# A change to a kernel

A Trainium2 kernel in raw Bass. Each change is traced through the code before it is run; then its result is given, and at the end why.

## The inputs

From the reference program:

~~~python
kernel_name = 'mk_xattn_ffn_d2_seqx_r8_b9f777'
~~~

The reference program's inputs, by name, type and shape:

~~~text
x: float32 [4, 256, 128]
ctx_1024: float32 [4, 256, 128]
L0_xattn_w_cq: float32 [128]
L0_xattn_b_cq: float32 []
L0_xattn_w_c: float32 [128]
L0_xattn_b_c: float32 []
L0_xattn_w_q: float32 [128]
L0_xattn_b_q: float32 []
L0_xattn_W_l: float32 [128, 512]
L0_xattn_b_l: float32 [128]
L0_ffn_Wg: float32 [128, 8]
L0_ffn_W1: float32 [8, 128, 256]
L0_ffn_W2: float32 [8, 128, 256]
L0_ffn_W3: float32 [8, 256, 128]
L1_xattn_W_q: float32 [128, 128]
L1_xattn_W_k: float32 [128, 128]
L1_xattn_W_v: float32 [128, 128]
L1_xattn_W_o: float32 [128, 128]
L1_xattn_b_o: float32 [128]
L1_ffn_kernel: bfloat16 [128, 128]
L1_ffn_input_scale: float32 [1]
L1_ffn_kernel_scale: float32 [1]
L1_ffn_bias: bfloat16 [128]
~~~

## The kernel

This version passes the check below. Parts that the changes do not touch are left out, as marked.

~~~python
import concourse.bass as bass
from concourse import mybir
from contextlib import ExitStack
P = 128
BATCH, SEQ = 4, 256
TOK = BATCH * SEQ
NT = TOK // P
TPB = SEQ // P
HALF = TOK // 2
TPH = NT // 2
E, HID = 8, 256
HB = HID // P
HALVES = ((0, TPH), (TPH, NT))
CHUNKS = ((0, TPH), (TPH, NT - TPB), (NT - TPB, NT))
ORDER = (0, 2, 1)
# ... lines 16 to 18 left out
G = HEADS // HPG
GROUPS = G * BATCH
QUAD = 32
COPIES = 4
SHIFT_ROW = COPIES - 1
ROTATION = 3
TURNED_AT = (2 * G - 1, 3 * G - 1, 4 * G - 1)
WARM_UP = 4
EPS = 1e-5
ATT_SCALE = HD ** -0.5
# ... lines 29 to 35 stand in the diff
    bf16, fp16 = mybir.dt.bfloat16, mybir.dt.float16
    i32, u32 = mybir.dt.int32, mybir.dt.uint32
    ALU = mybir.AluOpType
    ACT = mybir.ActivationFunctionType
    AX = mybir.AxisListType
    stack = ExitStack()
    with stack:
# ... lines 43 to 46 left out
        def plain(ap):
            return ap.bitcast(fp32)
        const = sb("const", [P, N_CONST])
        small = sb("small", [P, N_SMALL])
        ident = const[:, C_ID:C_ID + P]
        ident16 = sb("ident16", [P, P], bf16)
        expo = sb("expo", [P, NT])
        wl = sb("wl", [P, 4, P])
        bl = sb("bl", [P, P])
        wg = sb("wg", [P, E])
        wgs = sb("wgs", [P, 2, E], r32)
# ... lines 58 to 61 left out
        wq = sb("wq", [P, P])
        wk = sb("wk", [P, P])
        wv = sb("wv", [P, P])
        wo = sb("wo", [P, P])
        bo = sb("bo", [P, P])
        fk = sb("fk", [P, P], bf16)
        fb = sb("fb", [P, P], bf16)
        xs = sb("xs", [P, NT, P])
        xn = sb("xn", [P, NT, P])
        xT = sb("xT", [P, 2, TOK], r32)
        ctx = sb("ctx", [P, NT, P])
        ctxT = sb("ctxT", [P, TOK])
# ... lines 74 to 77 left out
        cT = sb("cT", [P, TOK])
        cpT = sb("cpT", [P, TOK])
        att = sb("att", [P, NT, SEQ])
# ... lines 81 to 83 left out
        nmax = sb("nmax", [P, NT])
        rsum = sb("rsum", [P, NT])
        rinv = sb("rinv", [P, NT])
        bsum = sb("bsum", [P, 2])
        cv = sb("cv", [P, NT])
        cw = sb("cw", [P, NT])
        bnmax = sb("bnmax", [BATCH, 1])
        bden = sb("bden", [BATCH, 2])
        bcol = sb("bcol", [P, TPB, BATCH])
        q2c = sb("q2c", [P, BATCH])
        w14 = sb("w14", [P, BATCH, P])
# ... lines 95 to 99 left out
        spare = sb("spare", [P, 1])
# ... lines 101 to 103 left out
        brow, bnorm = rwb[0:BATCH, 1, 0:SEQ], rwb[0:BATCH, 1, SEQ:2 * SEQ]
# ... lines 105 to 129 left out
        rs = sb("rs", [P, 3])
# ... lines 131 to 137 left out
        kq = sb("kq", [P, P], bf16)
        kovf = sb("kovf", [P, P], fp16)
        kv, kr = bl[:, :], rwb[:, 0, P:2 * P]
        res = cT[:, :].rearrange("p (t d) -> p t d", t=NT)
        lone = {i: stack.enter_context(nc.psum_tensor(f"bank{i}", [P, 512], fp32)) for i in (0, 1, 2, 7)}
# ... lines 143 to 148 stand in the diff
        def turning(m):
            return (2 - m) % ROTATION
        def score_bank(m, r):
            if m == 0 and r < HPG - 1:
                return 6
            return (turning(m) - (0, 1, 0, 2)[r]) % ROTATION
        def turn_bank(b, t):
            return 2 * t if b == BATCH - 1 else 7
        def output_bank(m):
            return m - (GROUPS - 2) if m >= GROUPS - 2 else 7
        def y_bank(n):
# ... lines 160 to 168 stand in the diff
           y_ps y_w y_out y_scaled y_added x3T_ps x3T_s q_ps q_hi q_lo bo_added
          s1_ps s1_max mT_ps qa_s s2_ps p_s v_s pv_ps o_ev oT_ps den_s ao_s aoT_ps aoT_ev wo_ps x3_s
          rs_s kv_s kovf_s fv_s q_s ovf_s f_s r_s r_pool nmr_s xq_s fT_ps fT_ev f_ps y_s
          yz_s out_s""".split()
        S = {n: sem(n) for n in names}
        block = stack.enter_context(nc.Block())
        @block.sync
        def _(sp):
# ... lines 177 to 189 stand in the diff
                    sp.dma_start(out[c:P:COPIES, g, :], plain(x[g * QUAD:(g + 1) * QUAD, n, cols]))\
                        .then_inc(S[f"staged{g}"], 16)
            sp.wait_ge(S["w12_hi"], E)
            sp.wait_ge(S["w12_lo"], E)
            sp.dma_start(kstage[SHIFT_ROW:P:COPIES, :, :], fixed_d).then_inc(S["fixed"], 16)
            sp.wait_ge(S["k_hi"], 1)
            sp.wait_ge(S["k_lo"], 1)
            for g in range(G):
                copied(kstage, kx, g, (0, 0, 1), slice(0, TOK))
            sp.wait_ge(S["q_hi"], 1)
            sp.wait_ge(S["q_lo"], 1)
            sp.wait_ge(S["kst_s"], G)
            for g in range(G):
                copied(qstage[0], qx, g, (0, 1, 0), slice(0, HALF))
            sp.wait_ge(S["y_ps"], UNITS)
            sp.dma_start(qstage[1][SHIFT_ROW:P:COPIES, :, :], fixed_d[:, :, 0:HALF]).then_inc(S["fixed"], 16)
            sp.wait_ge(S["q_hi"], 2)
            sp.wait_ge(S["q_lo"], 2)
            sp.wait_ge(S["qst_s"], G)
# ... lines 209 to 215 left out
        def _(pool):
            pool.memset(expo[:, :], -0.5)
            pool.memset(negm[:, :, :, :], 0.0)
            pool.memset(vones[:, :, :, :], 0.0).then_inc(S["v_zero"], 1)
            pool.wait_ge(S["v_zero"], 1)
            pool.memset(vones[:, :, :, HD:HD + 1], 1.0).then_inc(S["setup"], 1)
            def inverse_deviation(n, part, span):
                tiles = slice(*span)
                pool.wait_ge(S["var_s"], 2 * (n - 1) + part + 1)
                pool.tensor_tensor(rstd[:, tiles], vpe[:, tiles], expo[:, tiles], ALU.pow).then_inc(S["rstd_s"], 1)
                pool.wait_ge(S["rstd_s"], 2 * (n - 1) + part + 1)
            pool.wait_ge(S["setup"], 1)
            for h in range(2):
                inverse_deviation(1, h, HALVES[h])
            pool.wait_ge(S["ld_bl"], 16)
            for h in range(2):
                tiles = slice(*HALVES[h])
                pool.wait_ge(S["ln1"], HALVES[h][1])
# ... lines 234 to 254 stand in the diff
                pool.tensor_scalar(nmr[:, tiles], mv[:, tiles, 0], -1.0, None, ALU.mult).then_inc(S["nm3"], 1)
                pool.wait_ge(S["nm3"], part + 1)
                pool.tensor_tensor(nmr[:, tiles], nmr[:, tiles], rstd[:, tiles], ALU.mult).then_inc(S["mr3"], 1)
                pool.wait_ge(S["mr3"], part + 1)
            pool.wait_ge(S["k_hi"], 1)
            pool.tensor_tensor(kx[:, 1, :], kraw[:, :], plain(kx[:, 0, :]), ALU.subtract).then_inc(S["k_lo"], 1)
            deviation_and_shift(0)
            def stacked(g, to, stage, count, done):
                pool.wait_ge(S[f"staged{g}"], 16 * (COPIES - 1) * count)
                pool.tensor_copy(to, stage[:, g, :]).then_inc(S[done], 1)
            pool.wait_ge(S["fixed"], 16)
            for g in range(G):
                stacked(g, kst[:, g, :], kstage, 1, "kst_s")
            pool.wait_ge(S["uv_ps"], HB * (E + G))
            for g in range(G):
                stacked(g, qst[:, g, 0:HALF], qstage[0], 2, "qst_s")
            def values(b, first):
                if not first:
                    pool.wait_ge(S["pv_ps"], G * b)
                pool.wait_ge(S["v_ev"], 2)
                src = vall[:, TPB * b:TPB * (b + 1), :]
                pool.tensor_copy(vones[:, :, :, 0:HD], src.rearrange("p t (h d) -> p t h d", h=HEADS))\
                    .then_inc(S["v_s"], 1)
                pool.wait_ge(S["v_s"], b + 1)
            def add_bias(h):
                tiles = slice(*HALVES[h])
# ... lines 281 to 285 left out
            def weigh_copied(n):
                e, k = n % E, (n - LAST) % 2
                tiles = slice(*HALVES[n // E])
# ... lines 289 to 304 left out
            pool.wait_ge(S["fixed"], 2 * 16)
# ... lines 306 to 313 left out
            pool.tensor_tensor(fq[:, cols], fv[:, cols], fe[:, cols], ALU.add).then_inc(S["r_pool"], 1)
            inverse_deviation(4, 2, CHUNKS[2])
        @block.scalar
        def _(act):
            act.dma_start(const[:, :], const_d).then_inc(S["ld_const"], 16)
            act.dma_start(small[:, :], small_d).then_inc(S["ld_small"], 16)
            act.dma_start(wc, wc_d).then_inc(S["ld_wc"], 16)
            act.dma_start(bl[:, :], bl_d).then_inc(S["ld_bl"], 16)
            act.dma_start(wg[:, :], wg_d).then_inc(S["ld_wg"], 16)
# ... lines 323 to 339 stand in the diff
                    act.copy(w12[:, e, 0, :], w12raw[:, e, :]).then_inc(S["w12_hi"], 1)
            def turned(b):
                act.wait_ge(S["aT_ps"], b + 1)
                act.copy(attT[:, b, :, :], bk[2 + b][:, :]).then_inc(S["aT_ev2"], 1)
# ... lines 344 to 384 stand in the diff
            def normed_hi(h):
                act.wait_ge(S["xT_ps"], h + 1)
                act.copy(xT[:, 0, h * HALF:(h + 1) * HALF], bk[4 + h][:, :]).then_inc(S["xT_hi"], 1)
            def keys_out(h):
# ... lines 389 to 400 stand in the diff
                    act.activation(silus[:, k, :], bk[2 * k][:, :], ACT.Silu).then_inc(S["silu_s"], 1)
            def third_scaled(t):
                act.wait_ge(S["mr3"], t // TPH + 1)
                act.activation(xn[:, t, :], xs[:, t, :], ACT.Identity, scale=rstd[:, t:t + 1],
                               bias=nmr[:, t:t + 1]).then_inc(S["ln3"], 1)
            def logits_out(h):
                act.wait_ge(S["logitT_ps"], h + 1)
                act.copy(logitT[:, h * HALF:(h + 1) * HALF], bk[6][0:E, :]).then_inc(S["logitT_ev"], 1)
            def gap_tanh(h):
                tiles = slice(*HALVES[h])
                act.wait_ge(S["gap_s"], h + 1)
                act.activation(gap[:, 1, tiles], gap[:, 0, tiles], ACT.Tanh, scale=0.5).then_inc(S["gap_tanh"], 1)
# ... lines 413 to 416 left out
            def queries_hi(h):
                act.wait_ge(S["q_ps"], h + 1)
                act.copy(qx[:, 0, h * HALF:(h + 1) * HALF], bk[7][:, :]).then_inc(S["q_hi"], 1)
# ... lines 420 to 441 left out
            def act_group(m):
# ... lines 443 to 456 left out
                if m == 2:
                    for t in range(*HALVES[1]):
                        third_scaled(t)
                if m >= 2:
                    o_copy(m - 1)
# ... lines 462 to 475 stand in the diff
                    for t in range(*HALVES[0]):
                        third_scaled(t)
                if n == E + 3:
                    third_turned(0, TPH, 6, 0)
            act.activation(spare[:, :], const[:, C_ZERO:C_ZERO + 1], ACT.Exp)
# ... lines 481 to 483 left out
            def chunk_norm(c):
                act.wait_ge(S["nmr_s"], 1)
                for t in range(*CHUNKS[c]):
                    act.activation(f16[:, t * P:(t + 1) * P], xs[:, t, :], ACT.Identity, scale=rstd[:, t:t + 1],
                                   bias=nmr[:, t:t + 1]).then_inc(S["ln4_act"], 1)
            def chunk_v(c):
                cols = slice(CHUNKS[c][0] * P, CHUNKS[c][1] * P)
                if c == 1:
                    act.wait_ge(S["ln4_act"], TPB)
                else:
                    act.wait_ge(S["ln4"], TPH + TPB * (c // 2))
# ... lines 495 to 504 left out
            def chunk_scaled(c):
                cols = slice(CHUNKS[c][0] * P, CHUNKS[c][1] * P)
                act.wait_ge(S["f_ps"], ORDER.index(c) + 1)
                act.activation(yb[:, cols], bk[3 + c][:, 0:(CHUNKS[c][1] - CHUNKS[c][0]) * P], ACT.Copy,
                               scale=rs[:, 2:3]).then_inc(S["y_s"], 1)
# ... lines 510 to 525 left out
        def _(dve):
            def moments(n, span, ready):
# ... lines 528 to 532 left out
                for t in range(*span):
                    dve.wait_ge(S["stats_s"], NT * (n - 1) + t + 1)
                    dve.bn_aggr(mv[:, t, :], stats[:, t, :]).then_inc(S["mean_s"], 1)
                variance(n, span)
            def variance(n, span):
                dve.wait_ge(S["mean_s"], NT * (n - 1) + span[1])
                dve.tensor_scalar(vpe[:, slice(*span)], mv[:, slice(*span), 1], EPS, None, ALU.add)\
                    .then_inc(S["var_s"], 1)
            def scaled(n, part, span, out=xn):
                dve.wait_ge(S["mean_s"], NT * (n - 1) + span[1])
                dve.wait_ge(S["rstd_s"], 2 * (n - 1) + part + 1)
                for t in range(*span):
                    dve.tensor_scalar(out[:, t, :], xs[:, t, :], mv[:, t, 0:1], rstd[:, t:t + 1],
                                      ALU.subtract, ALU.mult).then_inc(S[f"ln{n}"], 1)
            def norm(n, ready):
                for h in range(2):
                    moments(n, HALVES[h], ready)
# ... lines 550 to 558 stand in the diff
                                  AX.X, ALU.max, negate=True).then_inc(S["s_max"], 1)
            def inverse_sum(b):
# ... lines 561 to 568 stand in the diff
                for t in tiles:
                    dve.tensor_tensor_reduce(ccT[:, t * P:(t + 1) * P], xn[:, t, :], wc, 1.0, 0.0, ALU.mult, ALU.add,
                                             cw[:, t:t + 1]).then_inc(S["cw_s"], 1)
# ... lines 572 to 610 stand in the diff
                    .then_inc(S["f_s"], 1)
                dve.wait_ge(S["f_s"], base + 1)
                dve.tensor_scalar(e, e, 2.0 ** -6, 1.5 * 2.0 ** 20, ALU.max, ALU.mult).then_inc(S["f_s"], 1)
                dve.wait_ge(S["f_s"], base + 2)
            def round_to_power(v, e, q, base):
                dve.tensor_tensor(q, v, e, ALU.add).then_inc(S["r_s"], 1)
                dve.wait_ge(S["r_s"], base + 1)
                dve.tensor_tensor(q, q, e, ALU.subtract).then_inc(S["q_s"], 1)
            def overflowed(dst, q, ovf, q_s, q_count, ovf_s, count):
                dve.wait_ge(S[q_s], q_count)
                dve.wait_ge(S[ovf_s], count)
                dve.scalar_tensor_tensor(dst, ovf, 0.0, q, ALU.mult, ALU.add).then_inc(S["xq_s"], 1)
            def product(h):
# ... lines 624 to 643 stand in the diff
                                  bk[4 + h][:, :].rearrange("p (t d) -> p t d", t=TPH), ALU.add)\
                    .then_inc(S["z_add"], 1)
            def added_moments(h):
                moments(2, HALVES[h], lambda t: dve.wait_ge(S["z_add"], h + 1))
            def normed_lo(h):
                cols = slice(h * HALF, (h + 1) * HALF)
# ... lines 650 to 663 stand in the diff
                dve.tensor_copy(logit[:, tiles, :], bk[7][:, 0:TPH * E].rearrange("p (t e) -> p t e", t=TPH))\
                    .then_inc(S["logit_ev"], 1)
                dve.wait_ge(S["logit_ev"], h + 1)
                for t in range(*HALVES[h]):
                    dve.max(top[:, t, :], logit[:, t, :]).then_inc(S["top_s"], 1)
                dve.wait_ge(S["top_s"], TPH * (h + 1))
                dve.tensor_copy(leader, top[:, tiles, 0]).then_inc(S["route_s"], 1)
# ... lines 671 to 673 left out
            def routing(h):
                tiles = slice(*HALVES[h])
# ... lines 676 to 679 left out
                dve.tensor_copy(topf, topi[:, tiles, 0:2]).then_inc(S["route_s"], 1)
# ... lines 681 to 731 left out
            def maxima(m, *pieces):
                for r in pieces:
# ... lines 734 to 736 left out
                    c0 = SHIFT_ROW + QUAD * r
# ... lines 738 to 747 left out
            def normalise(b, t):
                bank = bk[turn_bank(b, t)]
# ... lines 750 to 762 left out
            def dve_group(m):
# ... lines 764 to 783 left out
                if m == GROUPS - 1:
                    moments(4, CHUNKS[0], lambda t: dve.wait_ge(S["x3_s"], t // TPB + 1))
                    add_attention(b - 1, slice(TPB * (b - 1), TPB * b))
# ... lines 787 to 796 stand in the diff
                if n == UNITS - 2:
                    dve.wait_ge(S["setup"], 1)
                if n >= UNITS - 2:
# ... lines 800 to 808 left out
            def chunk_out(c):
                cols = slice(CHUNKS[c][0] * P, CHUNKS[c][1] * P)
                tiles = slice(*CHUNKS[c])
# ... lines 812 to 819 left out
            def shift(c):
                tiles = slice(*CHUNKS[c])
# ... lines 822 to 831 left out
                    dve.tensor_tensor(fq[:, cols], fq[:, cols], fe[:, cols], ALU.subtract).then_inc(S["q_s"], 1)
                else:
                    round_to_power(fv[:, cols], fe[:, cols], fq[:, cols], ORDER.index(c))
            def chunk_overflowed(c):
                cols = slice(CHUNKS[c][0] * P, CHUNKS[c][1] * P)
                count = ORDER.index(c) + 1
# ... lines 838 to 859 left out
        def _(pe):
# ... lines 861 to 863 left out
                return pe.matmul(out, w[1], x[0], start=False, stop=stop)
            def turn(ln, out, bank, h):
                for t in range(TPH):
# ... lines 867 to 875 stand in the diff
            pe.wait_ge(S["setup"], 1)
            for _ in range(WARM_UP):
                pe.matmul(bk[7][:, 0:SEQ], negm[:, 0, 0, :], negm[:, 1, :, :].rearrange("p t c -> p (t c)"),
# ... lines 879 to 893 stand in the diff
                        ins = pe.transpose(bk[2 + b][:, q * SEQ + t * P:q * SEQ + (t + 1) * P],
# ... lines 895 to 945 stand in the diff
                    tile = h * TPH + t
                    out = bk[4 + h][:, t * P:(t + 1) * P]
                    cols = slice(tile * P, (tile + 1) * P)
                    pe.matmul(out, c2qT[:, cols], wl[:, 1, :], start=t == 0, stop=False)
                    pe.matmul(out, ccT[:, cols], wl[:, 2, :], start=False, stop=False)
            def contexted(h):
                for t in range(TPH):
                    tile = h * TPH + t
                    pe.wait_ge(S["w14_s"], tile // TPB + 1)
# ... lines 955 to 981 stand in the diff
                    pe.wait_ge(S["logitT_ev"], 1)
                cols = slice(h * HALF, (h + 1) * HALF)
                ins = three(bk[6][0:E, :], (wgs[:, 0, :], wgs[:, 1, :]), (xT[:, 0, cols], xT[:, 1, cols]), True, True)
# ... lines 985 to 994 left out
            def up(n, blocks=range(HB)):
                h, e = n // E, n % E
                pe.wait_ge(S["w12_lo"], e + 1)
                cols = slice(h * HALF, (h + 1) * HALF)
                x = (xT[:, 0, cols], xT[:, 1, cols])
                for k in blocks:
                    if n == 0 and k == 1:
                        pe.wait_ge(S["k_out"], 2)
                    for w, used in enumerate(("silu_s", "hid_s")):
                        if n > 0:
                            pe.wait_ge(S[used], HB * (n - 1) + k + 1)
                        c0 = w * HID + k * P
                        ins = three(bk[2 * k + w][:, :], (w12[:, e, 0, c0:c0 + P], w12[:, e, 1, c0:c0 + P]),
                                    x, True, True)
                    ins.then_inc(S["uv_ps"], 1)
            def down(n):
# ... lines 1011 to 1019 left out
                for t in range(TPH):
                    rows = slice(t * P, (t + 1) * P)
# ... lines 1022 to 1029 left out
            def scores(m, r):
# ... lines 1031 to 1046 left out
                rows, c0 = slice(QUAD * r, QUAD * (r + 1)), b * SEQ
# ... lines 1048 to 1059 left out
            def shifted_scores(m):
# ... lines 1061 to 1064 left out
                g, c0 = m % G, m // G * SEQ
                for t in range(TPB):
                    for j in range(HPG):
                        if m > 0 and t == 0 and j % 2 == 0:
                            pe.wait_ge(S["p_s"], 2 * (m - 1) + j // 2 + 1)
                        rows = slice(QUAD * j, QUAD * (j + 1))
# ... lines 1071 to 1074 left out
            def outputs(m):
                bank = output_bank(m)
# ... lines 1077 to 1129 left out
            def pe_group(m):
# ... lines 1131 to 1153 left out
                    bank7_free(m)
                    outputs(m - 1)
                if final:
                    output_layer(BATCH - 2)
# ... lines 1158 to 1169 stand in the diff
                up(n)
                if n == 4:
                    logits_turned(1)
                if n == UNITS - 5:
                    turn("ln3", "x3T_ps", 6, 0)
# ... lines 1175 to 1204 left out
            def chunk_turn(c):
                pe.wait_ge(S["xq_s"], ORDER.index(c) + 2)
                for t in range(*CHUNKS[c]):
                    c0 = (t - CHUNKS[c][0]) * P // 2
# ... lines 1209 to 1211 left out
            def chunk_product(c):
                pe.wait_ge(S["fT_ev"], ORDER.index(c) + 1)
                for t in range(*CHUNKS[c]):
                    c0 = (t - CHUNKS[c][0]) * P
# ... lines 1216 to 1225 left out
def kernel(**inputs):
# ... lines 1227 to 1231 left out
    def rows(v):
        return np.ascontiguousarray(np.broadcast_to(v.reshape(1, -1), (P, v.size)))
    def tiles(v):
        return np.ascontiguousarray(v.reshape(NT, P, P).transpose(1, 0, 2))
    fixed = np.zeros((QUAD, G, TOK), np.float32)
    fixed[::HD] = 1.0
    const = np.zeros((P, N_CONST), np.float32)
    const[:, C_IOTA:C_IOTA + E] = np.arange(E)
    const[:, C_ID:C_ID + P] = np.eye(P)
# ... lines 1241 to 1247 stand in the diff
        "wl": np.ascontiguousarray(a["L0_xattn_W_l"].T.reshape(4, P, P).transpose(1, 0, 2)),
        "bl": rows(a["L0_xattn_b_l"]), "wg": a["L0_ffn_Wg"],
        "w12": np.ascontiguousarray(np.concatenate([a["L0_ffn_W1"], a["L0_ffn_W2"]], axis=2).transpose(1, 0, 2)),
        "w3": np.ascontiguousarray(a["L0_ffn_W3"].reshape(E, HB, P, P).transpose(2, 0, 1, 3).reshape(P, E, HB * P)),
        "wq": a["L1_xattn_W_q"], "wk": a["L1_xattn_W_k"], "wv": a["L1_xattn_W_v"], "wo": a["L1_xattn_W_o"],
        "bo": rows(a["L1_xattn_b_o"]), "fixed": fixed, "fk": a["L1_ffn_kernel"], "fb": rows(a["L1_ffn_bias"]),
# ... lines 1254 to 1261 left out
~~~

## The check

Each version is built for the chip and then run in the instruction-level simulator with its race detector on. The run must end, and the outputs must be finite and agree with the reference within bounds. A version can fail by a data race, a semaphore race, a deadlock, NaN or inf, wrong values, a read of memory that it has not written, or a refusal by the build. The simulator fills memory that was never written with NaN and refuses most reads of bytes that still belong to an earlier tile.

## Change 1, to the kernel above

~~~diff
--- before.py
+++ after.py
@@ -29,7 +29,7 @@
 C_IOTA, C_ID = 0, E
 C_ZERO = C_IOTA
 N_CONST = C_ID + P
-S_WCQ, S_WQ, S_B, S_SIN, S_SK, N_SMALL = 0, 1, 2, 5, 6, 7
+S_WCQ, S_WQ, S_B, S_SIN, S_SK, S_WC, N_SMALL = 0, 1, 2, 5, 6, 7, 8
 def build(nc, x_d, ctx_d, ctxT_d, small_d, wc_d, const_d, wl_d, bl_d, wg_d, w12_d, w3_d,
           wq_d, wk_d, wv_d, wo_d, bo_d, fixed_d, fk_d, fb_d, out_d):
     fp32, r32 = mybir.dt.float32, mybir.dt.float32r
@@ -143,6 +143,7 @@
         pair = [stack.enter_context(nc.psum_tensor(f"banks{i}{i + 1}", [P, 1024], fp32)) for i in (3, 5)]
         bk = [lone[i] if i in lone else pair[(i - 3) // 2][:, 512 * ((i - 3) % 2):512 * ((i - 3) % 2 + 1)]
               for i in range(8)]
+        dots = bk[7][:, 24:24 + TPH]
         leader = bk[7][:, 64:64 + TPH]
         topf, shares = (bk[7][:, c0:c0 + 2 * TPH].rearrange("p (t r) -> p t r", r=2) for c0 in (72, 80))
         second = bk[7][:, P:P + TPH * E].rearrange("p (t e) -> p t e", t=TPH)
@@ -160,9 +161,9 @@
             return 7 if n >= UNITS - 2 else 4 + n % 2
         LAST = UNITS - 3
         names = """
-          ld_x0 ld_x1 ld_ctx ld_const ld_small ld_wc ld_fk ld_bl ld_wl ld_wg ld_w12 ld_w3 ld_att stored setup ident16_s v_zero w12_hi w12_lo k_ps k_out k_hi k_lo fixed staged0 staged1 staged2 staged3 kst_s qst_s
+          ld_x0 ld_x1 ld_ctx ld_ctxT ld_const ld_small ld_wc ld_fk ld_bl ld_wl ld_wg ld_w12 ld_w3 ld_att stored setup ident16_s v_zero w12_hi w12_lo k_ps k_out k_hi k_lo fixed staged0 staged1 staged2 staged3 kst_s qst_s
           wg_hi wg_lo v_ps v_ev bl_added stats_s var_s mean_s rstd_s ln1     ln2
-            nm3 mr3 ln3     ln4 ln4_act cT_ps cT_ev cT_ev2 cpT_ev cw_s wl0_ps s_ps s_max s_exp s_rinv s_norm s_norm2 aT_ps
+            nm3 mr3 ln3     ln4 ln4_act cT_ps cT_ev cpT_ev cpT_ev2 cw_s wl0_ps s_ps s_max s_exp s_rinv s_norm aT_ps
           aT_ev aT_ev2 c2q_ps c2q_ev cc_ev bsum_s cv_s row_ps row_max row_exp row_inv row_norm bcol_ps bcol_ev q2c_ps q2c_ev
           w14_s z_ps z_add xT_ps xT_hi xT_lo logitT_ps logitT_ev logit_ps logit_ev top_s topi_s gap_s gap_tanh
           route_s uv_ps silu_s hid_s
@@ -177,13 +178,17 @@
             for h in range(2):
                 tiles = slice(*HALVES[h])
                 sp.dma_start(xs[:, tiles, :], x_d[:, tiles, :]).then_inc(S[f"ld_x{h}"], 16)
-            sp.dma_start(ctxT[:, :], ctxT_d).then_inc(S["ld_ctx"], 16)
+            sp.dma_start(ctxT[:, :], ctxT_d).then_inc(S["ld_ctxT"], 16)
             sp.dma_start(ctx[:, :, :], ctx_d).then_inc(S["ld_ctx"], 16)
             sp.dma_start(wl[:, :, :], wl_d).then_inc(S["ld_wl"], 16)
+            for dst, src in ((wq[:, :], wq_d), (wk[:, :], wk_d), (wv[:, :], wv_d), (wo[:, :], wo_d), (bo[:, :], bo_d),
+                             (fb[:, :], fb_d)):
+                sp.dma_start(dst, src).then_inc(S["ld_att"], 16)
             sp.wait_ge(S["ld_x1"], 16)
             sp.wait_ge(S["ld_const"], 16)
             sp.dma_start(w12raw, w12_d).then_inc(S["ld_w12"], 16)
-            sp.wait_ge(S["ld_ctx"], 32)
+            sp.wait_ge(S["ld_ctxT"], 16)
+            sp.wait_ge(S["ld_ctx"], 16)
             sp.dma_start(w3raw, w3_d).then_inc(S["ld_w3"], 16)
             def copied(out, x, g, parts, cols):
                 for c, n in enumerate(parts):
@@ -234,21 +239,16 @@
                 pool.tensor_tensor(xs[:, tiles, :], xs[:, tiles, :],
                                    bl[:, :].unsqueeze(1).broadcast_to([P, TPH, P]), ALU.add)\
                     .then_inc(S["bl_added"], 1)
-            for b in range(BATCH):
-                t = TPB * b + 1
-                pool.wait_ge(S["s_rinv"], b + 1)
-                pool.tensor_tensor(att[:, t, :], att[:, t, :], rinv[:, t:t + 1].broadcast_to([P, SEQ]), ALU.mult)\
-                    .then_inc(S["s_norm2"], 1)
             def w12_lo(*experts):
                 for e in experts:
                     pool.wait_ge(S["w12_hi"], e + 1)
                     pool.tensor_tensor(w12[:, e, 1, :], w12raw[:, e, :], plain(w12[:, e, 0, :]), ALU.subtract)\
                         .then_inc(S["w12_lo"], 1)
-            w12_lo(0, 1, 2, 3, 4)
+            w12_lo(0, 1, 2)
             for h in range(2):
                 inverse_deviation(2, h, HALVES[h])
             pool.wait_ge(S["ln2"], NT)
-            w12_lo(5, 6, 7)
+            w12_lo(3, 4, 5, 6, 7)
             def deviation_and_shift(part):
                 tiles = slice(*HALVES[part])
                 inverse_deviation(3, part, HALVES[part])
@@ -323,17 +323,14 @@
             act.dma_start(fk[:, :], fk_d).then_inc(S["ld_fk"], 16)
             act.wait_ge(S["ld_const"], 16)
             act.copy(ident16[:, :], ident).then_inc(S["ident16_s"], 1)
-            for dst, src in ((wq[:, :], wq_d), (wk[:, :], wk_d), (wv[:, :], wv_d), (wo[:, :], wo_d), (bo[:, :], bo_d),
-                             (fb[:, :], fb_d)):
-                act.dma_start(dst, src).then_inc(S["ld_att"], 16)
             act.wait_ge(S["ld_small"], 16)
-            for h in range(2):
-                cols = slice(h * HALF, (h + 1) * HALF)
-                act.wait_ge(S["cT_ps"], h + 1)
-                act.activation(cpT[:, cols], bk[h][:, :], ACT.Identity, scale=small[:, S_WCQ:S_WCQ + 1],
-                               bias=small[:, S_WQ:S_WQ + 1]).then_inc(S["cpT_ev"], 1)
-                if h == 0:
-                    act.copy(cT[:, cols], bk[h][:, :]).then_inc(S["cT_ev"], 1)
+            act.wait_ge(S["cT_ps"], 1)
+            act.activation(cpT[:, 0:HALF], bk[0][:, :], ACT.Identity, scale=small[:, S_WCQ:S_WCQ + 1],
+                           bias=small[:, S_WQ:S_WQ + 1]).then_inc(S["cpT_ev"], 1)
+            def keep(h):
+                if h == 1:
+                    act.wait_ge(S["cpT_ev2"], 1)
+                act.copy(cT[:, h * HALF:(h + 1) * HALF], bk[h][:, :]).then_inc(S["cT_ev"], 1)
             def w12_hi(*experts):
                 act.wait_ge(S["ld_w12"], 16)
                 for e in experts:
@@ -344,41 +341,34 @@
             def query_context(h):
                 act.wait_ge(S["c2q_ps"], h + 1)
                 act.copy(c2qT[:, h * HALF:(h + 1) * HALF], bk[h][:, :]).then_inc(S["c2q_ev"], 1)
-            for t in range(NT):
-                act.wait_ge(S["s_max"], t // TPB + 1)
-                c0 = (t % TPB) * SEQ
-                act.activation(att[:, t, :], bk[2 + t // TPB][:, c0:c0 + SEQ], ACT.Exp,
-                               bias=nmax[:, t:t + 1], accum_out=rsum[:, t:t + 1]).then_inc(S["s_exp"], 1)
+            def weights(*tiles):
+                for t in tiles:
+                    act.wait_ge(S["s_max"], t // TPB + 1)
+                    c0 = (t % TPB) * SEQ
+                    act.activation(att[:, t, :], bk[2 + t // TPB][:, c0:c0 + SEQ], ACT.Exp,
+                                   bias=nmax[:, t:t + 1], accum_out=rsum[:, t:t + 1]).then_inc(S["s_exp"], 1)
+            keep(0)
+            weights(0, 1, 2, 3)
+            keep(1)
+            weights(4, 5, 6)
+            act.wait_ge(S["row_max"], 1)
+            act.activation(brow, bk[6][0:BATCH, 0:SEQ], ACT.Exp, bias=bnmax[:, :], accum_out=bden[:, 0:1])\
+                .then_inc(S["row_exp"], 1)
+            weights(7)
+            w12_hi(0)
+            query_context(0)
+            turned(2)
             act.wait_ge(S["ld_fk"], 16)
             act.wait_ge(S["rs_s"], 2)
             act.wait_ge(S["bl_added"], 2)
             act.activation(kv, fk[:, :], ACT.Copy, scale=rs[:, 1:2]).then_inc(S["kv_s"], 1)
-            turned(1)
-            w12_hi(0)
-            turned(2)
-            query_context(0)
-            act.wait_ge(S["row_max"], 1)
-            act.activation(brow, bk[6][0:BATCH, 0:SEQ], ACT.Exp, bias=bnmax[:, :], accum_out=bden[:, 0:1])\
-                .then_inc(S["row_exp"], 1)
+            w12_hi(1)
             turned(3)
-            act.wait_ge(S["row_inv"], 1)
-            act.activation(bnorm, brow, ACT.Copy, scale=bden[:, 1:2]).then_inc(S["row_norm"], 1)
-            w12_hi(1)
-            act.wait_ge(S["bcol_ps"], 1)
-            act.copy(bcol[:, :, :], bk[7][:, 0:TPB * BATCH].rearrange("p (t b) -> p t b", t=TPB))\
-                .then_inc(S["bcol_ev"], 1)
-            query_context(1)
+            act.activation(spare[:, :], const[:, C_ZERO:C_ZERO + 1], ACT.Silu)
+            w12_hi(2)
             act.wait_ge(S["ld_wg"], 16)
             act.copy(wgs[:, 0, :], wg[:, :]).then_inc(S["wg_hi"], 1)
-            w12_hi(2)
-            act.wait_ge(S["q2c_ps"], 1)
-            act.copy(q2c[:, :], bk[7][:, 16:16 + BATCH]).then_inc(S["q2c_ev"], 1)
-            w12_hi(3, 4, 5)
-            act.wait_ge(S["q_s"], 1)
-            act.activation(kovf[:, :], kr, ACT.Copy, scale=144.0).then_inc(S["kovf_s"], 1)
-            w12_hi(6, 7)
-            act.activation(spare[:, :], const[:, C_ZERO:C_ZERO + 1], ACT.Silu)
-            act.wait_ge(S["ld_att"], 6 * 16)
+            query_context(1)
             def values_out(h):
                 act.wait_ge(S["v_ps"], h + 1)
                 act.copy(vall[:, h * TPH:(h + 1) * TPH, :], bk[6 + h][:, :]).then_inc(S["v_ev"], 1)
@@ -389,12 +379,10 @@
                 act.wait_ge(S["k_ps"], h + 1)
                 act.copy(kraw[:, h * HALF:(h + 1) * HALF], bk[2 + h][:, :]).then_inc(S["k_out"], 1)
             keys_out(0)
-            values_out(0)
-            values_out(1)
+            keys_out(1)
             normed_hi(0)
-            keys_out(1)
-            def gates(n, first):
-                for k in range(HB):
+            def gates(n, first, blocks=range(HB)):
+                for k in blocks:
                     act.wait_ge(S["uv_ps"], HB * n + k + 1)
                     if not first:
                         act.wait_ge(S["hid_s"], HB * (n - 1) + k + 1)
@@ -462,14 +450,25 @@
             for n in range(UNITS):
                 if n == 4:
                     logits_out(1)
-                gates(n, n == 0)
+                if n == 1:
+                    gates(n, False, (0,))
+                    normed_hi(1)
+                    logits_out(0)
+                    gates(n, False, (1,))
+                else:
+                    gates(n, n == 0)
                 if n == UNITS - 4:
                     queries_hi(0)
                 if n == 2:
                     act.copy(kx[:, 0, :], kraw[:, :]).then_inc(S["k_hi"], 1)
                 if n == 0:
-                    normed_hi(1)
-                    logits_out(0)
+                    values_out(0)
+                    values_out(1)
+                    w12_hi(3)
+                    act.wait_ge(S["q_s"], 1)
+                    act.activation(kovf[:, :], kr, ACT.Copy, scale=144.0).then_inc(S["kovf_s"], 1)
+                if n in (2, 3):
+                    w12_hi(2 * n, 2 * n + 1)
                 if n in (1, 5):
                     gap_tanh(n // 5)
                 if n == E + 2:
@@ -550,9 +549,11 @@
                 for h in range(2):
                     scaled(n, h, HALVES[h])
             norm(1, lambda t: dve.wait_ge(S[f"ld_x{t // TPH}"], 16))
-            def keep(h):
-                dve.wait_ge(S["cpT_ev"], h + 1)
-                dve.tensor_copy(cT[:, h * HALF:(h + 1) * HALF], bk[h][:, :]).then_inc(S["cT_ev2"], 1)
+            def projected():
+                dve.wait_ge(S["cT_ps"], 2)
+                dve.wait_ge(S["ld_small"], 16)
+                dve.tensor_scalar(cpT[:, HALF:TOK], bk[1][:, :], small[:, S_WCQ:S_WCQ + 1], small[:, S_WQ:S_WQ + 1],
+                                  ALU.mult, ALU.add).then_inc(S["cpT_ev2"], 1)
             def score_max(b):
                 dve.wait_ge(S["s_ps"], b + 1)
                 dve.tensor_reduce(nmax[:, TPB * b:TPB * (b + 1)], bk[2 + b][:, :].rearrange("p (t q) -> p t q", t=TPB),
@@ -561,8 +562,9 @@
                 dve.wait_ge(S["s_exp"], TPB * (b + 1))
                 dve.reciprocal(rinv[:, TPB * b:TPB * (b + 1)], rsum[:, TPB * b:TPB * (b + 1)]).then_inc(S["s_rinv"], 1)
                 dve.wait_ge(S["s_rinv"], b + 1)
-                dve.tensor_scalar(att[:, TPB * b, :], att[:, TPB * b, :], rinv[:, TPB * b:TPB * b + 1], None, ALU.mult)\
-                    .then_inc(S["s_norm"], 1)
+                for t in range(TPB * b, TPB * (b + 1)):
+                    dve.tensor_scalar(att[:, t, :], att[:, t, :], rinv[:, t:t + 1], None, ALU.mult)\
+                        .then_inc(S["s_norm"], 1)
             def weighed(*tiles):
                 dve.wait_ge(S["ln1"], NT)
                 dve.wait_ge(S["ld_wc"], 16)
@@ -572,39 +574,48 @@
             def turned(b):
                 dve.wait_ge(S["aT_ps"], b + 1)
                 dve.tensor_copy(attT[:, b, :, :], bk[2 + b][:, :]).then_inc(S["aT_ev"], 1)
-            dve.wait_ge(S["ld_small"], 16)
-            dve.tensor_tensor(bsum[:, 0:1], small[:, S_B:S_B + 1], small[:, S_B + 1:S_B + 2], ALU.add)\
-                .then_inc(S["bsum_s"], 1)
-            dve.wait_ge(S["bsum_s"], 1)
-            dve.tensor_tensor(bsum[:, 1:2], bsum[:, 0:1], small[:, S_B + 2:S_B + 3], ALU.add)\
-                .then_inc(S["bsum_s"], 1)
-            dve.reciprocal(rs[:, 0:2], small[:, S_SIN:S_SIN + 2]).then_inc(S["rs_s"], 1)
-            dve.tensor_tensor(rs[:, 2:3], small[:, S_SIN:S_SIN + 1], small[:, S_SK:S_SK + 1], ALU.mult)\
-                .then_inc(S["rs_s"], 1)
+            def scalars():
+                dve.wait_ge(S["ld_small"], 16)
+                dve.tensor_tensor(bsum[:, 0:1], small[:, S_B:S_B + 1], small[:, S_B + 1:S_B + 2], ALU.add)\
+                    .then_inc(S["bsum_s"], 1)
+                dve.reciprocal(rs[:, 0:2], small[:, S_SIN:S_SIN + 2]).then_inc(S["rs_s"], 1)
+                dve.tensor_tensor(rs[:, 2:3], small[:, S_SIN:S_SIN + 1], small[:, S_SK:S_SK + 1], ALU.mult)\
+                    .then_inc(S["rs_s"], 1)
+                dve.wait_ge(S["bsum_s"], 1)
+                dve.tensor_tensor(bsum[:, 1:2], bsum[:, 0:1], small[:, S_B + 2:S_B + 3], ALU.add)\
+                    .then_inc(S["bsum_s"], 1)
+            weighed(4, 5, 6)
             score_max(0)
-            keep(1)
+            weighed(7)
             score_max(1)
-            weighed(0, 1)
+            projected()
+            inverse_sum(0)
+            inverse_sum(1)
             score_max(2)
-            inverse_sum(0)
+            scalars()
             score_max(3)
-            inverse_sum(1)
-            weighed(2)
-            inverse_sum(2)
-            turned(0)
-            weighed(3, 4, 5)
-            inverse_sum(3)
-            weighed(6, 7)
-            dve.wait_ge(S["cw_s"], NT)
+            dve.wait_ge(S["cw_s"], TPH)
+            dve.wait_ge(S["wl0_ps"], 1)
             dve.wait_ge(S["s_max"], BATCH)
             dve.wait_ge(S["bsum_s"], 2)
-            dve.scalar_tensor_tensor(cv[:, :], cw[:, :], bsum[:, 1:2], nmax[:, :], ALU.add, ALU.subtract)\
-                .then_inc(S["cv_s"], 1)
+            for h, dot in enumerate((dots, cw[:, TPH:NT])):
+                tiles = slice(*HALVES[h])
+                dve.scalar_tensor_tensor(cv[:, tiles], dot, bsum[:, 1:2], nmax[:, tiles], ALU.add, ALU.subtract)\
+                    .then_inc(S["cv_s"], 1)
+            turned(0)
             dve.wait_ge(S["row_ps"], 1)
             dve.tensor_reduce(bnmax[:, :], bk[6][0:BATCH, 0:SEQ], AX.X, ALU.max, negate=True)\
                 .then_inc(S["row_max"], 1)
+            turned(1)
+            inverse_sum(2)
             dve.wait_ge(S["row_exp"], 1)
             dve.reciprocal(bden[:, 1:2], bden[:, 0:1]).then_inc(S["row_inv"], 1)
+            dve.wait_ge(S["row_inv"], 1)
+            dve.tensor_scalar(bnorm, brow, bden[:, 1:2], None, ALU.mult).then_inc(S["row_norm"], 1)
+            inverse_sum(3)
+            dve.wait_ge(S["bcol_ps"], 1)
+            dve.tensor_copy(bcol[:, :, :], bk[7][:, 0:TPB * BATCH].rearrange("p (t b) -> p t b", t=TPB))\
+                .then_inc(S["bcol_ev"], 1)
             def power_of_two(v, e, scaled_s, count, base):
                 dve.wait_ge(S[scaled_s], count)
                 dve.tensor_scalar(e.bitcast(i32), v.bitcast(i32), 0x7F800000, None, ALU.bitwise_and)\
@@ -624,20 +635,16 @@
                 cols = slice(h * HALF, (h + 1) * HALF)
                 dve.wait_ge(S["c2q_ev"], h + 1)
                 dve.tensor_tensor(ccT[:, cols], bk[h][:, :], cT[:, cols], ALU.mult).then_inc(S["cc_ev"], 1)
-            product(0)
+            def keyed_weights(h):
+                dve.wait_ge(S["q2c_ps"], h + 1)
+                dve.wait_ge(S["ld_wl"], 16)
+                cols = slice(2 * h, 2 * h + 2)
+                dve.tensor_copy(q2c[:, cols], bk[7][:, 16 + 2 * h:18 + 2 * h]).then_inc(S["q2c_ev"], 1)
+                dve.wait_ge(S["q2c_ev"], h + 1)
+                for b in range(2 * h, 2 * h + 2):
+                    dve.scalar_tensor_tensor(w14[:, b, :], wl[:, 3, :], q2c[:, b:b + 1], bk[7][:, SEQ:SEQ + P], ALU.mult,
+                                             ALU.add).then_inc(S["w14_s"], 1)
             ke = bk[6][:, SEQ:SEQ + P]
-            power_of_two(kv, ke, "kv_s", 1, 0)
-            round_to_power(kv, ke, kr, 0)
-            product(1)
-            dve.wait_ge(S["q2c_ev"], 1)
-            dve.wait_ge(S["wl0_ps"], 1)
-            dve.wait_ge(S["ld_wl"], 16)
-            for b in range(BATCH):
-                dve.scalar_tensor_tensor(w14[:, b, :], wl[:, 3, :], q2c[:, b:b + 1], bk[7][:, SEQ:SEQ + P], ALU.mult,
-                                         ALU.add).then_inc(S["w14_s"], 1)
-            dve.wait_ge(S["wg_hi"], 1)
-            dve.tensor_tensor(wgs[:, 1, :], wg[:, :], plain(wgs[:, 0, :]), ALU.subtract).then_inc(S["wg_lo"], 1)
-            dve.wait_ge(S["bl_added"], 2)
             def context_added(h):
                 dve.wait_ge(S["z_ps"], h + 1)
                 dve.tensor_tensor(xs[:, h * TPH:(h + 1) * TPH, :], xs[:, h * TPH:(h + 1) * TPH, :],
@@ -650,14 +657,21 @@
                 dve.wait_ge(S["xT_hi"], h + 1)
                 dve.tensor_tensor(xT[:, 1, cols], bk[4 + h][:, :], plain(xT[:, 0, cols]), ALU.subtract)\
                     .then_inc(S["xT_lo"], 1)
+            product(0)
+            keyed_weights(0)
+            dve.wait_ge(S["bl_added"], 2)
             context_added(0)
             added_moments(0)
+            keyed_weights(1)
+            product(1)
+            scaled(2, 0, HALVES[0])
+            dve.wait_ge(S["wg_hi"], 1)
+            dve.tensor_tensor(wgs[:, 1, :], wg[:, :], plain(wgs[:, 0, :]), ALU.subtract).then_inc(S["wg_lo"], 1)
+            normed_lo(0)
+            power_of_two(kv, ke, "kv_s", 1, 0)
+            round_to_power(kv, ke, kr, 0)
             context_added(1)
-            scaled(2, 0, HALVES[0])
             added_moments(1)
-            normed_lo(0)
-            scaled(2, 1, HALVES[1])
-            overflowed(kq[:, :], kr, kovf[:, :], "q_s", 1, "kovf_s", 1)
             def leaders(h):
                 tiles = slice(*HALVES[h])
                 dve.wait_ge(S["logit_ps"], h + 1)
@@ -787,10 +801,13 @@
             for n in range(UNITS):
                 hidden(n)
                 if n == 0:
+                    scaled(2, 1, HALVES[1])
+                if n == 1:
                     normed_lo(1)
-                if n in (0, 4):
+                    overflowed(kq[:, :], kr, kovf[:, :], "q_s", 1, "kovf_s", 1)
+                if n in (1, 4):
                     leaders(n // 4)
-                if n in (1, 5):
+                if n in (2, 5):
                     routing(n // 5)
                 if n == UNITS - 4:
                     queries_lo(0)
@@ -867,9 +884,6 @@
                     pe.wait_ge(S[ln], h * TPH + t + 1)
                     ins = pe.transpose(bk[bank][:, t * P:(t + 1) * P], xn[:, h * TPH + t, :], ident)
                 ins.then_inc(S[out], 1)
-            def keep_warm(bank, count):
-                for _ in range(count):
-                    pe.matmul(bk[bank][:, 0:P], ident, ident, start=True, stop=True)
             def fill(bank, count):
                 for _ in range(count):
                     pe.matmul(bk[bank][:, :], xT[:, 0, 0:P], xT[:, 0, 0:HALF], start=True, stop=True)
@@ -879,15 +893,14 @@
                           start=True, stop=True)
             pe.wait_ge(S["ld_const"], 16)
             def scores_of(b):
-                pe.wait_ge(S["cpT_ev"], b // 2 + 1)
+                pe.wait_ge(S["cpT_ev" if b < 2 else "cpT_ev2"], 1)
                 for t in range(TPB):
                     tile = b * TPB + t
                     ins = pe.matmul(bk[2 + b][:, t * SEQ:(t + 1) * SEQ], cpT[:, tile * P:(tile + 1) * P],
                                     ctxT[:, b * SEQ:(b + 1) * SEQ], start=True, stop=True)
                 ins.then_inc(S["s_ps"], 1)
             def attention_turned(b):
-                pe.wait_ge(S["s_norm"], b + 1)
-                pe.wait_ge(S["s_norm2"], b + 1)
+                pe.wait_ge(S["s_norm"], TPB * (b + 1))
                 for t in range(TPB):
                     tile = b * TPB + t
                     for q in range(TPB):
@@ -895,51 +908,46 @@
                                            att[:, tile, q * P:(q + 1) * P], ident)
                 ins.then_inc(S["aT_ps"], 1)
             turn("ln1", "cT_ps", 0, 0)
-            pe.wait_ge(S["ld_ctx"], 32)
+            pe.wait_ge(S["ld_ctxT"], 16)
             scores_of(0)
+            scores_of(1)
             turn("ln1", "cT_ps", 1, 1)
-            for b in range(1, BATCH):
-                scores_of(b)
+            pe.wait_ge(S["cT_ev"], 1)
+            for t in range(TPH):
+                pe.matmul(dots[:, t:t + 1], cT[:, t * P:(t + 1) * P], small[:, S_WC:S_WC + 1], start=True, stop=True)
+            scores_of(2)
+            scores_of(3)
             pe.wait_ge(S["ld_wl"], 16)
             pe.matmul(bk[7][:, SEQ:SEQ + P], ident, wl[:, 0, :], start=True, stop=True).then_inc(S["wl0_ps"], 1)
             def context_to_query(b):
-                if b == 0:
-                    pe.wait_ge(S["aT_ev"], 1)
+                if b < 2:
+                    pe.wait_ge(S["aT_ev"], b + 1)
                 else:
-                    pe.wait_ge(S["aT_ev2"], b)
-                pe.wait_ge(S["cT_ev"], 1)
-                if b > 1:
-                    pe.wait_ge(S["cT_ev2"], 1)
+                    pe.wait_ge(S["aT_ev2"], b - 1)
+                pe.wait_ge(S["cT_ev"], b // 2 + 1)
+                pe.wait_ge(S["ld_ctx"], 16)
                 for q in range(TPB):
                     ins = pe.matmul(bk[b // 2][:, (b % 2) * SEQ:(b % 2 + 1) * SEQ], ctx[:, b * TPB + q, :],
                                     attT[:, b, q, :], start=q == 0, stop=q == TPB - 1)
                 if b % 2:
                     ins.then_inc(S["c2q_ps"], 1)
-            keep_warm(6, 5)
-            attention_turned(0)
-            keep_warm(6, 3)
-            attention_turned(1)
-            keep_warm(6, 3)
-            attention_turned(2)
-            context_to_query(0)
-            context_to_query(1)
             def project_keys(h):
                 ins = pe.matmul(bk[2 + h][:, :], wk[:, :], ctxT[:, h * HALF:(h + 1) * HALF], start=True, stop=True)
                 ins.then_inc(S["k_ps"], 1)
-            pe.wait_ge(S["ld_att"], 6 * 16)
-            project_keys(0)
-            pe.wait_ge(S["cv_s"], 1)
+            attention_turned(0)
+            pe.wait_ge(S["cv_s"], 2)
             for t in range(TPB):
                 ins = pe.matmul(bk[6][0:BATCH, t * P:(t + 1) * P], cv[:, t:NT:TPB], ident, start=True, stop=True)
             ins.then_inc(S["row_ps"], 1)
-            attention_turned(3)
-            context_to_query(2)
-            context_to_query(3)
+            attention_turned(1)
+            context_to_query(0)
+            context_to_query(1)
             pe.wait_ge(S["row_norm"], 1)
             for t in range(TPB):
                 ins = pe.transpose(bk[7][:, t * BATCH:(t + 1) * BATCH], bnorm[:, t * P:(t + 1) * P],
                                    ident[0:BATCH, 0:BATCH])
             ins.then_inc(S["bcol_ps"], 1)
+            attention_turned(2)
             def queried(h, tiles=range(TPH)):
                 pe.wait_ge(S["cc_ev"], h + 1)
                 for t in tiles:
@@ -955,27 +963,36 @@
                     ins = pe.matmul(bk[4 + h][:, t * P:(t + 1) * P], cT[:, tile * P:(tile + 1) * P],
                                     w14[:, tile // TPB, :], start=False, stop=t == TPH - 1)
                 ins.then_inc(S["z_ps"], 1)
-            queried(0, range(0, 2))
-            pe.wait_ge(S["bcol_ev"], 1)
-            for b in range(BATCH):
-                for t in range(TPB):
-                    ins = pe.matmul(bk[7][:, 16 + b:17 + b], xn[:, b * TPB + t, :], bcol[:, t, b:b + 1],
-                                    start=t == 0, stop=t == TPB - 1)
-            ins.then_inc(S["q2c_ps"], 1)
-            queried(0, range(2, TPH))
-            contexted(0)
-            queried(1)
-            contexted(1)
-            pe.wait_ge(S["ld_att"], 6 * 16)
-            pe.wait_ge(S["q_s"], 1)
-            for h in range(2):
+            def batch_keys(h):
+                pe.wait_ge(S["bcol_ev"], 1)
+                if h == 1:
+                    pe.wait_ge(S["w14_s"], 2)
+                for b in range(2 * h, 2 * h + 2):
+                    for t in range(TPB):
+                        ins = pe.matmul(bk[7][:, 16 + b:17 + b], xn[:, b * TPB + t, :], bcol[:, t, b:b + 1],
+                                        start=t == 0, stop=t == TPB - 1)
+                ins.then_inc(S["q2c_ps"], 1)
+            def values(h):
+                pe.wait_ge(S["q_s"], 1)
                 for t in range(TPH):
                     tile = h * TPH + t
                     ins = pe.matmul(bk[6 + h][:, t * P:(t + 1) * P], ctxT[:, tile * P:(tile + 1) * P], wv[:, :],
                                     start=True, stop=True)
                 ins.then_inc(S["v_ps"], 1)
+            batch_keys(0)
+            queried(0)
+            contexted(0)
+            batch_keys(1)
+            attention_turned(3)
+            context_to_query(2)
+            context_to_query(3)
+            pe.wait_ge(S["ld_att"], 6 * 16)
+            project_keys(0)
+            project_keys(1)
+            queried(1, range(0, 2))
             turn("ln2", "xT_ps", 4, 0)
-            project_keys(1)
+            queried(1, range(2, TPH))
+            contexted(1)
             def logits(h):
                 pe.wait_ge(S["wg_lo"], 1)
                 if h == 1:
@@ -1158,12 +1175,14 @@
                     fill(2, 2)
             pe.wait_ge(S["xT_lo"], 1)
             up(0)
+            values(0)
+            values(1)
+            up(1, (0,))
             turn("ln2", "xT_ps", 5, 1)
             pe.wait_ge(S["v_ev"], 2)
             logits(0)
-            up(1, (0,))
+            up(1, (1,))
             logits_turned(0)
-            up(1, (1,))
             for n in range(2, UNITS):
                 if n == 3:
                     pe.wait_ge(S["xT_lo"], 2)
@@ -1241,7 +1260,7 @@
     small = np.concatenate(
         [a["L0_xattn_w_cq"].reshape(P, 1), a["L0_xattn_w_q"].reshape(P, 1),
          rows(a["L0_xattn_b_cq"]), rows(a["L0_xattn_b_c"]), rows(a["L0_xattn_b_q"]),
-         rows(a["L1_ffn_input_scale"]), rows(a["L1_ffn_kernel_scale"])], axis=1)
+         rows(a["L1_ffn_input_scale"]), rows(a["L1_ffn_kernel_scale"]), a["L0_xattn_w_c"].reshape(P, 1)], axis=1)
     arrays = {
         "x": tiles(a["x"]), "ctx": tiles(a["ctx_1024"]), "ctxT": np.ascontiguousarray(a["ctx_1024"].reshape(TOK, P).T),
         "small": small, "wc": rows(a["L0_xattn_w_c"]), "const": const,
~~~

### Trace

1. The hunks in order:
 - `S_WC` column added to `small`; N_SMALL becomes 8.
 - `dots` = bank 7 columns 24:28.
 - Semaphores: `ld_ctxT` and `cpT_ev2` added; `cT_ev2` and `s_norm2` removed.
 - sync: the six attention weight loads move here; ctxT and ctx get separate semaphores.
 - gpsimd: odd-tile att scaling removed; w12_lo regrouped to 0-2, then 3-7.
 - scalar: cpT only for half 0, both `keep`, `weights(...)`, new order of `query_context` and `turned`; `turned(1)`, bnorm, bcol and q2c leave it; keys, values and gates reordered.
 - vector: `projected`, both att tiles per batch, bnorm, bcol, `keyed_weights(h)`, new order; hidden-loop work moves by one unit.
 - PE: keep_warm removed, dots matmuls added, `batch_keys`, `values`, new order on banks 0-7.
 - host: w_c appended to `small`.

2. Is `small` wide enough and loaded? The columns are 1+1+3+1+1+1 = 8 = N_SMALL, and S_WC = 7 is the last. PE reads it after `scores_of(0)` waits on `cpT_ev` 1, which scalar increments after `ld_small` 16. The moving operand is [P,1] fp32 and the output is a PSUM column. That closes.

3. Does cT half 0 exist for dots? PE waits `cT_ev` 1, from `keep(0)`. Vector reads dots after `wl0_ps` 1, which PE increments on a later matmul; the Trainium skill (TensorE page) states that MATMULs complete in program order. The next PE write to bank 7 is the bcol transpose, behind `row_norm` 1, itself after cv on the vector queue. `cw_s` TPH = 4 matches the four tiles 4,5,6,7. Closed.

4. Halves of cpT: scores b=0,1 wait on `cpT_ev` and read columns 0:512. b=2,3 wait on `cpT_ev2`, from `projected`, and read 512:1024. `keep(1)` on bank 1 waits `cpT_ev2` 1, so the scalar and vector reads of bank 1 do not overlap. Closed.

5. Counts for att: `inverse_sum` gives two `s_norm` per batch, and `attention_turned(b)` waits 2(b+1): 2, 4, 6, 8. The vector instruction covers the odd tile that gpsimd dropped. Exp of tiles 4,5,6 gives `s_exp` 7, enough for `inverse_sum(2)` (6). Tile 7 gives 8 after `row_exp`. `row_max` precedes `inverse_sum(2)` on vector and needs only `row_ps`, which needs `cv_s` 2. No cycle.

6. Early PE queue: attention_turned(0), row, attention_turned(1), context_to_query(0), (1), bcol, attention_turned(2), batch_keys(0), queried(0), contexted(0), batch_keys(1), attention_turned(3), context_to_query(2), (3). attT readers: b=0 waits `aT_ev` 1, b=1 waits `aT_ev` 2, b=2 waits `aT_ev2` 1, b=3 waits `aT_ev2` 2. Scalar calls turned(2) then turned(3), so the values match the batches.

7. Who still reads each bank when PE overwrites it? `attention_turned(2)` writes bk[4], and scalar reads it in `turned(2)`: `act.copy(attT[:, b, :, :], bk[2 + b][:, :])`, then `aT_ev2` 1. `queried(0)` writes `out = bk[4 + h][:, t * P:(t + 1) * P]` with h=0, so bank 4, the first matmul having `start=t == 0`. Its only wait is `pe.wait_ge(S["cc_ev"], h + 1)`, value 1. Does `cc_ev` 1 imply that turned(2) finished? It comes from `product(0)`, which waits `c2q_ev` 1, from `query_context(0)`. The scalar queue now reads `query_context(0)` then `turned(2)`, so that increment precedes the copy of bank 4. It proves nothing about it.

8. Can another wait close it? `batch_keys(0)` waits `bcol_ev` 1. Vector gets there through `inverse_sum(3)` (`s_exp` 8, scalar's weights(7), before turned(2)), `row_exp` 1 (earlier still) and `bcol_ps` (PE, before attention_turned(2)). Nothing in product(0) or before it waits on a scalar increment from turned(2) or later: `kv_s`, `wg_hi` and `c2q_ev` 2 are all consumed later. The first PE wait on `aT_ev2` is in `context_to_query(2)`, after queried(0) and contexted(0). In the old order, context_to_query(2) and (3) stood before queried(0), and `turned(2)` stood before `query_context(0)`; both orderings are gone. The overwrite of bank 4 by PE is therefore unordered against scalar's read of the whole bank. The PSUM page of the Trainium skill calls for such pairs to be guarded per bank and quadrant; these share all four quadrants.

9. Same question for h=1: `queried(1, range(0, 2))` writes bank 5 after context_to_query(3) waited `aT_ev2` 2, so turned(3) is done. Bank 2 for `project_keys(0)`: context_to_query(0) waited `aT_ev` 1. Bank 3: `aT_ev` 2. Bank 1 for context_to_query(2): `cT_ev` 2 follows `cpT_ev2`. These close.

10. Bank 7 in the key part: vector reads columns 16:18 and 256:384 in `keyed_weights(0)`. `batch_keys(1)` waits `w14_s` 2, then vector reads after `q2c_ps` 2. `values(1)` overwrites bank 7 after contexted(1), which waited `w14_s` 4. Bank 6: `values(0)` waits `q_s` 1, after the last read of ke. Closed.

11. Deadlock later: attention_turned(3) needs `w14_s` 2, then scalar's turned(3), query_context(1), product(1), queried(1). No back edge. turn of ln2 tiles 0-3 needs rstd from gpsimd, after w12_lo(2), which needs `w12_hi` 3, placed before query_context(1). In the unit loop: values after up(0), values_out after gates(0), turn to bank 5 after up(1,(0,)), scaled(2,1) after hidden(0), normed_hi(1) between the gates of n=1. `w12_hi` reaches 4 at n=0, 6 at n=2 and 8 at n=3, ahead of up(4), up(6) and later. No cycle is seen in printed lines.

12. Weighing: counts, halves and queue orders hold. The one fault is the bank 4 pair, `turned(2)` on scalar against `queried(0)` on PE, unordered on every schedule because no semaphore chain joins them. In time the copy may well finish first, so values might survive, but the detector judges ordering. The forecast is a data race.

Verdict before the run: it fails with a data race (chance of passing: 8 in 100).

### Result

The version failed with a data race.

~~~text
PsumBankConflict: PSUM bank conflict (core 0): PE WRITE(banks34) and the earlier Activation READ(banks34) both use PSUM bank 5, partitions 0-31, and nothing orders them: the earlier instruction is Activation instruction #22 and engine PE is only synchronized with Activation instructions through #21.
Prior Instruction I-295 : ACT TensorCopy wait:S[aT_ps]>=3 out=[dt.float32@attT_set+1024:[[2048, 128], [1, 512]]] in=[dt.float32@banks34_set+512:[[1024, 128], [1, 512]]]  update:S[aT_ev2]++1
Current Instruction I-1572 :  PE Matmult wait:S[cc_ev]>=1 out=[dt.float32@banks34_set+512:[[1024, 128], [1, 128]]] in=[dt.float32@wl_set+128:[[512, 128], [1, 128]], dt.float32@cpT_set:[[1024, 128], [1, 128]]] start_tensor_calc=True stop_tensor_calc=False tile_size=(128, 128) tile_position=(0, 0) 
~~~

## Trying a fix

Steps 7 and 8 found this. ACT I-295 is `turned(2)`, waiting `aT_ps` 3; PE I-1572 is the first matmul of `queried(0)`, waiting `cc_ev` 1. Both use `banks34` offset 512, the code's `bk[4]`, printed as bank 5. `aT_ev2` 1 is the missing wait.

~~~diff
--- before.py
+++ after.py
@@ -981,4 +981,5 @@
                 ins.then_inc(S["v_ps"], 1)
             batch_keys(0)
+            pe.wait_ge(S["aT_ev2"], 1)
             queried(0)
             contexted(0)
~~~

`aT_ev2` 1 is raised by the scalar copy out of `bk[4]`, so PE cannot overwrite it early. That copy needs `aT_ps` 3 and `c2q_ps` 1, both issued before `queried(0)`, so no cycle arises. `queried(1)` already follows `aT_ev2` 2. The remaining risk is a second fault hidden by this one, likely in buffers whose aliases stand in left-out lines, since keys and values moved. The printed bank hand-overs close, which favours a pass. Chance of passing: 77 in 100.

The patched version passed the check.

The run confirms the added `pe.wait_ge(S["aT_ev2"], 1)` before `queried(0)`: the race is gone and no hidden fault appeared, though the patched version was not run on a chip. It cures the fault with the one missing order and keeps the change's new sequence. The same wait inside `queried`, before its first matmul, would serve too. The forecast's worry about aliased buffers rested on left-out lines.

## Why change 1 failed

The deciding rule is that two engines on one PSUM bank and quadrant must be ordered, as the message and the Trainium skill's PSUM page have it. Before the change two orders, among others, protected the bank: `turned(2)` preceded `query_context(0)` on scalar, and `context_to_query(2)` waited for `aT_ev2` before `queried(0)` on PE. By that page an overlap on a chip raises `PSUM_COLLISION` and mostly gives the reader wrong data; nothing prevented one here.

The trace in hindsight. Steps 7 and 8 decided it: step 7 found the unguarded pair, and step 8 ruled out every other chain to scalar's `turned(2)`. The remark in step 12 that the copy "may well finish first" is a guess about timing that no run shows. The pass of the patched version bears out, for the simulator, the closings in steps 3, 9, 10 and 11; no second fault was named.

To carry over. When copies out of PSUM are reordered on one engine and their consumers on another, check for each overwrite that a wait, or a chain of waits, orders it after the last read by each other engine of the same bank and quadrants. A semaphore raised by an earlier instruction on the reader's queue does not cover a later read.
